# A change to a kernel

A Trainium2 kernel in raw Bass. Each change is traced through the code before it is run; then its result is given, and at the end why.

## The inputs

The reference program's inputs, by name, type and shape:

~~~text
L0_attn_x: float32 [4, 256, 256]
L0_attn_w_qkv: float32 [256, 768]
L0_attn_q_scale: float32 [16]
L0_attn_k_scale: float32 [16]
L0_attn_norm1_w: float32 [256]
L0_attn_norm2_w: float32 [256]
L0_attn_gg_w1: float32 [256, 64]
L0_attn_gg_w2: float32 [64, 1]
L0_attn_w_o: float32 [256, 256]
L0_attn_mem_w1: float32 [256, 1024]
L0_attn_mem_w2: float32 [1024, 256]
L0_attn_ffn_w1: float32 [256, 682]
L0_attn_ffn_w3: float32 [256, 682]
L0_attn_ffn_w2: float32 [682, 256]
L0_ffn_W_up: float32 [256, 256]
L0_ffn_W_down: float32 [256, 256]
L0_ffn_W_gate: float32 [8, 256]
L0_ffn_W_expert: float32 [256, 256]
L1_attn_W_DKV_w: float32 [64, 256]
L1_attn_W_DKV_b: float32 [64]
L1_attn_W_UK_w: float32 [2048, 64]
L1_attn_W_UK_b: float32 [2048]
L1_attn_W_UV_w: float32 [2048, 64]
L1_attn_W_UV_b: float32 [2048]
L1_attn_W_KR_w: float32 [64, 128]
L1_attn_W_KR_b: float32 [64]
L1_attn_W_DQ_w: float32 [192, 256]
L1_attn_W_DQ_b: float32 [192]
L1_attn_W_UQ_w: float32 [2048, 192]
L1_attn_W_UQ_b: float32 [2048]
L1_attn_W_QR_w: float32 [64, 128]
L1_attn_W_QR_b: float32 [64]
L1_attn_W_O_w: float32 [256, 2048]
L1_attn_W_O_b: float32 [256]
L1_ffn_gate_w: float32 [16, 256]
L1_ffn_w1: float32 [16, 352, 256]
L1_ffn_w2: float32 [16, 256, 176]
L1_ffn_shared_w1: float32 [704, 256]
L1_ffn_shared_w2: float32 [256, 352]
~~~

## The kernel

This version passes the check below. Parts that the changes do not touch are left out, as marked.

~~~python
from contextlib import ExitStack
import numpy as np
import concourse.bass as bass
from concourse import mybir
F32 = mybir.dt.float32
R32 = mybir.dt.float32r
BF16 = mybir.dt.bfloat16
I32 = mybir.dt.int32
ALU = mybir.AluOpType
ACT = mybir.ActivationFunctionType
AX_X = mybir.AxisListType.X
T = 1024
NT = T // 128
SLOT = 832
NRAW = 3
NPART = 4
NMORE = 3
LAG = 5
NEG = -1.0e30
SM_OFF = {}
_at = 0
for _name, _n in (("ident", 128), ("cos", 32), ("sin", 32), ("qs", 16), ("ks", 16), ("dk", 2), ("dq", 2),
# ... lines 23 to 25 left out
SM_N = _at
CHUNKS = [("qkv0", 832, True), ("qkv1", 832, True)]
# ... lines 28 to 35 left out
CH_OFF = {}
# ... lines 37 to 40 left out
W_N = _at
class Engine:
    def __init__(self, sem):
        self.sem, self.count, self.todo, self.seen = sem, 0, [], {}
    def wait(self, *tokens):
        for sem, value in tokens:
            if self.seen.get(id(sem), 0) < value:
                self.seen[id(sem)] = value
                self.todo.append(lambda e, s=sem, v=value: e.wait_ge(s, v))
    def op(self, f, *tokens, signal=True):
        self.wait(*tokens)
        if signal:
            self.count += 1
            self.todo.append(lambda e: f(e).then_inc(self.sem, 1))
            return (self.sem, self.count)
        self.todo.append(f)
        return None
    def dma(self, out, in_, sem, value, *tokens):
        self.wait(*tokens)
        self.todo.append(lambda e: e.dma_start(out, in_).then_inc(sem, 16))
        return (sem, value)
    def play(self, e):
        for f in self.todo:
            f(e)
class Slot:
    def __init__(self, *parts):
        self.parts, self.free = parts, ()
class Ring:
    def __init__(self, slots):
        self.slots, self.at = slots, 0
    def take(self):
        s = self.slots[self.at % len(self.slots)]
        self.at += 1
        assert s.free is not None
        free, s.free = s.free, None
        return s, free
def build(nc, x, w, sm, sel, out):
    outer = ExitStack()
    with outer:
        def sb(name, shape, dt=F32, ctx=outer):
            return ctx.enter_context(nc.sbuf_tensor(name, shape, dt))
        def semaphore(name):
            return outer.enter_context(nc.semaphore(name))
        banks = [outer.enter_context(nc.psum_tensor(f"ps{i}", [128, 512], F32)) for i in range(8)]
        bank_free = [()] * 8
        def bank_ring(ids):
            r = Ring([Slot(banks[i]) for i in ids])
            for s, i in zip(r.slots, ids):
                s.free = bank_free[i]
            return r
        def ring_done(r, ids):
            for s, i in zip(r.slots, ids):
                bank_free[i] = s.free
        pe = Engine(semaphore("s_pe"))
        dve = Engine(semaphore("s_dve"))
        act = Engine(semaphore("s_act"))
        pool = Engine(semaphore("s_pool"))
        sp = Engine(semaphore("s_sp"))
        XO = sb("XO", [128, NT, 256])
        X1 = sb("X1", [128, NT, 256])
        NB = sb("NB", [128, NT, 256])
        AO = sb("AO", [128, NT, 256])
        AT = (sb("ATh", [128, 2, T], R32), sb("ATl", [128, 2, T], R32))
        BT = (sb("BTh", [128, 2, T], R32), sb("BTl", [128, 2, T], R32))
        SM = sb("SM", [128, SM_OFF["mask0"][0]])
        sm_ = lambda n: SM[:, SM_OFF[n][0]:SM_OFF[n][1]]
        ident = sm_("ident")
        raws = [(sb(f"wr{i}", [128, SLOT]), semaphore(f"s_w{i}")) for i in range(NRAW)]
        parts = [(sb(f"wh{i}", [128, SLOT], R32), sb(f"wl{i}", [128, SLOT], R32)) for i in range(NPART)]
        NTW = (sb("NTh", [128, 8, 256], R32), sb("NTl", [128, 8, 256], R32))
        MTW = (sb("MTh", [128, 2, 1024], R32), sb("MTl", [128, 2, 1024], R32))
        RTW = (sb("RTh", [128, 2, 16], R32), sb("RTl", [128, 2, 16], R32))
# ... lines 113 to 122 left out
        s_in = semaphore("s_in")
        s_sm = semaphore("s_sm")
        s_out = semaphore("s_out")
        xv = x.rearrange("(t p) d -> p t d", p=128)
        s_x2 = semaphore("s_x2")
# ... lines 128 to 132 left out
        slots = [[b, (), len(CHUNKS)] for b in parts]
        def more_slots(bufs, last, token):
            slots.extend([b, token, index[last]] for b in bufs)
            pump()
# ... lines 137 to 168 left out
        def chunk(name):
            i = index[name]
            if CHUNKS[i][2]:
                hi, lo = slot_of[i][0]
                return hi, lo, split_done[i]
            return raws[i % NRAW][0], None, loaded[i]
        def chunk_done(name, token):
            i = index[name]
            if CHUNKS[i][2]:
                slot_of[i][1:] = [(token,), slot_of[i][2], i]
            else:
                raw_read[i] = token
            pump()
# ... lines 182 to 184 left out
        s_mk = semaphore("s_mk")
        masks = AO[:, :, :].rearrange("p t d -> p (t d)")[:, 0:896]
        t_mk = sp.dma(masks, sm[:, n_early:], s_mk, 16)
        def mm3(o, terms, *tokens, first=True, last=True, skip=False, signal=True):
            n = len(terms)
            pe.wait(*tokens)
            t = None
            for i, ((lh, ll), (rh, rl)) in enumerate(terms):
                for c, (a, b) in enumerate(((lh, rh), (lh, rl), (ll, rh))):
                    fin = i == n - 1 and c == 2
                    t = pe.op(lambda e, a=a, b=b, s=(first and i == 0 and c == 0), p=(last and fin):
                              e.matmul(o, a, b, start=s, stop=p, skip_group_check=skip), signal=fin and signal)
            return t
        def split_from(hi, lo, src, *tokens, scale=None):
            if scale is None:
                a = act.op(lambda e: e.copy(hi, src), *tokens)
                return dve.op(lambda e: e.tensor_tensor(lo, src, hi.bitcast(F32), ALU.subtract), a)
            a = act.op(lambda e: e.activation(hi, src, ACT.Copy, scale=scale), *tokens)
            return dve.op(lambda e: e.scalar_tensor_tensor(out=lo, in0=src, scalar=scale, in1=hi.bitcast(F32),
                                                           op0=ALU.mult, op1=ALU.subtract), a)
        def turn(src, dst, ring, half, ready, free=(), scale=None):
            done = []
            for k in range(2):
# ... lines 208 to 218 left out
            return done[-1]
        def tilemean(src, half, ready):
            for c in range(4):
                t = half * 4 + c
                a = dve.op(lambda e, t=t: e.bn_stats(st[:, t, :], src[:, t, :]), ready[c], signal=True)
                a = dve.op(lambda e, t=t: e.bn_aggr(mv[:, t, :], st[:, t, :]), a)
            return a
        def rsqrt_small(o, i, *tokens):
            n = i.shape[-1]
            return pool.op(lambda e: e.tensor_tensor(o, i, negh[:, 0:n], ALU.pow), t_negh, *tokens)
        def rsqrt_newton(y, v, hx, tmp, *tokens):
            dve.op(lambda e: e.tensor_scalar(hx, v, -0.5, None, ALU.mult), *tokens)
            d = dve.op(lambda e: e.tensor_scalar(y.bitcast(I32), v.bitcast(I32), -0.5, 1597463007.0, ALU.mult, ALU.add))
            for _ in range(3):
                d = dve.op(lambda e: e.tensor_tensor(tmp, y, y, ALU.mult), d)
                d = dve.op(lambda e: e.tensor_tensor(tmp, tmp, hx, ALU.mult), d)
                d = dve.op(lambda e: e.scalar_tensor_tensor(out=y, in0=tmp, scalar=1.5, in1=y, op0=ALU.add,
                                                            op1=ALU.mult), d)
            return d
        def layernorm(src, dst, half, ready, free=()):
            a = tilemean(src, half, ready)
            hs = slice(half * 4, half * 4 + 4)
            a = dve.op(lambda e: e.tensor_scalar(ve[:, hs], mv[:, hs, 1], 1e-5, None, ALU.add), a)
            p = rsqrt_small(rs[:, hs], ve[:, hs], a)
            out_ = []
            for c in range(4):
                t = half * 4 + c
                out_.append(dve.op(lambda e, t=t: e.tensor_scalar(dst[:, t, :], src[:, t, :], mv[:, t, 0:1],
                                   rs[:, t:t + 1], ALU.subtract, ALU.mult), p, *free))
            return out_
        l0 = ExitStack()
        VK = sb("VK", [128, NT, 16 * 33], ctx=l0)
        QKT = sb("QKT", [128, 4, T], ctx=l0)
        KB = [sb("KB0", [128, 8, 256], ctx=l0)]
# ... lines 253 to 266 left out
        CT = sb("CT", [128, 2, 2, 16], ctx=lq)
        ST = sb("ST", [128, 2, 2, 16], ctx=lq)
# ... lines 269 to 333 left out
        def first_norm(half):
            hs = slice(half * 4, half * 4 + 4)
            xn[half] = layernorm(XO, X1, half, [t_x[half]] * 4)
            a = dve.op(lambda e, hs=hs: e.tensor_tensor(v2[:, hs], rs[:, hs], rs[:, hs], ALU.mult))
            a = dve.op(lambda e, hs=hs: e.tensor_tensor(v2[:, hs], v2[:, hs], mv[:, hs, 1], ALU.mult), a)
            a = dve.op(lambda e, hs=hs: e.tensor_scalar(v2[:, hs], v2[:, hs], 1e-6, None, ALU.add), a)
            p = rsqrt_small(r2[:, hs], v2[:, hs], a)
            rd0[half] = [dve.op(lambda e, t=t: e.tensor_scalar(NB[:, t, :], X1[:, t, :], r2[:, t:t + 1], None, ALU.mult), p,
                                xn[half][t % 4]) for t in range(half * 4, half * 4 + 4)]
        def first_turn(half):
            t_h[half] = turn(NB, AT, ring4, half, rd0[half], scale=sm_("nw")[:, 0:2])
# ... lines 345 to 351 left out
        def project(t):
# ... lines 353 to 365 left out
            QK, QS = s1.parts[0], s2.parts[0]
# ... lines 367 to 381 left out
        def head_norms(b):
            cs = slice(b * 64, b * 64 + 64)
            d = dve.op(lambda e: e.tensor_scalar(sso[:, cs], sso[:, cs], 1.0 / 16, 1e-6, ALU.mult, ALU.add), t_sq[2 * b + 1])
            t_rope[2 * b] = t_rope[2 * b + 1] = rsqrt_newton(rq[:, cs], sso[:, cs], hx[:, :], ntmp[:, :], d)
            ag = act.op(lambda e: e.activation(gt[:, 2 * b:2 * b + 2], gz[:, 2 * b:2 * b + 2], ACT.Tanh, scale=0.5),
                        t_gz[2 * b + 1])
            held[("g", b)] = dve.op(lambda e: e.scalar_tensor_tensor(out=gq[:, 2 * b:2 * b + 2], in0=gt[:, 2 * b:2 * b + 2],
                                    scalar=1.0, in1=sm_("dk"), op0=ALU.add, op1=ALU.mult), ag)
        def rotate(t):
# ... lines 391 to 393 left out
            QK, QS, QR = s1.parts[0], s2.parts[0], s3.parts[0]
# ... lines 395 to 409 left out
        def rotated(t):
            tt = t % 2
            s1, s2, s3, dc, pq = held[t]
            QS, QR = s2.parts[0], s3.parts[0]
# ... lines 414 to 454 left out
        ring_done(ring4, (4, 5, 6, 7))
        lq_end = (last_of(pe), last_of(act), last_of(dve), last_of(pool))
        lq.close()
        KB.append(sb("KB1", [128, 8, 256], ctx=l0))
        P0 = [sb(f"P0{i}", [128, 4, 128], ctx=l0) for i in range(2)]
        P1 = [sb(f"P1{i}", [128, 2, 256], ctx=l0) for i in range(3)]
        SS = [sb(f"SS{i}", [128, 512], ctx=l0) for i in range(2)]
        PT = [sb(f"PT{i}", [128, 512], ctx=l0) for i in range(3)]
        t_cb = act.op(lambda e: e.copy(identb[:, :], ident), t_sm)
        t_cb = act.op(lambda e: e.copy(mb0[:, :], masks[:, 0:512]), t_mk)
        t_cb = act.op(lambda e: e.copy(mb1[:, :], masks[:, 512:896]))
        for b in P1:
            t_p1z = pool.op(lambda e, b=b: e.memset(b[:, :, 0:64], 0.0), *lq_end)
        rS, rT, rO, rM = bank_ring((0, 1, 2)), bank_ring((3, 4)), bank_ring((5, 6)), bank_ring((7,))
        pr0 = Ring([Slot(b) for b in P0])
        pr1 = Ring([Slot(b) for b in P1])
        ssr = Ring([Slot(b) for b in SS])
        ptr = Ring([Slot(b) for b in PT])
        for r in (pr0, pr1, ssr, ptr):
            for s in r.slots:
                s.free = lq_end
        mxr = Ring([Slot(mx[:, i, :]) for i in range(6)])
        rcr = Ring([Slot(rc[:, i, :], rg[:, i, :]) for i in range(4)])
        kbr = Ring([Slot(b) for b in KB])
        kbr.slots[1].free = lq_end
        units = []
        for b in range(4):
# ... lines 482 to 487 left out
        def make_kb(b, g):
            s, fr = kbr.take()
            for h in range(8):
                eng = dve if h % 2 else pool
                tk = eng.op(lambda e, h=h, s=s: e.tensor_scalar(
                    s.parts[0][:, h, :], QKT[:, 2 + g, b * 256:(b + 1) * 256], sm_("mh")[:, h:h + 1], 0.0,
                    ALU.mult, ALU.add), t_qkt[2 * b], t_qkt[2 * b + 1], *fr)
                if h == 6:
                    tp = tk
            kb_now[(b, g)] = (s, (tp, tk))
        def scores(u):
            b, g, qt, h0, nh = u
            kb, tk = kb_now[(b, g)]
            s, fr = rS.take()
            bk = s.parts[0]
            n = 512 if qt == 0 else 384
            cols = slice(0, 128) if qt == 0 else slice(64, 256)
            pe.op(lambda e: e.matmul(bk[:, 0:n], QKT[:, g, b * 256 + qt * 128:b * 256 + qt * 128 + 128],
                                     kb.parts[0][:, h0:h0 + nh, cols], start=True, stop=False), *tk, *fr, signal=False)
            p = pe.op(lambda e: e.matmul(bk[:, 0:n], identb[:, :], (mb0 if qt == 0 else mb1)[:, :], start=False,
                                         stop=True), t_cb)
            if h0 + nh == 8 and qt == 1:
                kb.free = (p,)
            sm1, fm = mxr.take()
            m = sm1.parts[0]
            v = bk[:, 0:n].rearrange("p (h k) -> p h k", h=nh)
            d1 = dve.op(lambda e: e.tensor_reduce(m[:, 0:nh], v, AX_X, ALU.max), p, *fm)
            s2, f2 = ssr.take()
            d2 = dve.op(lambda e: e.tensor_tensor(s2.parts[0][:, 0:n].rearrange("p (h k) -> p h k", h=nh), v,
                                                  m[:, 0:nh].unsqueeze(2).to_broadcast([128, nh, n // nh]),
                                                  ALU.subtract), d1, *f2)
            s.free = (d2,)
            sm1.free = (d2,)
            s3, f3 = (pr0 if qt == 0 else pr1).take()
            dst = s3.parts[0][:, :, :] if qt == 0 else s3.parts[0][:, :, 64:256]
            a = act.op(lambda e: e.activation(dst, s2.parts[0][:, 0:n].rearrange("p (h k) -> p h k", h=nh), ACT.Exp),
                       d2, *f3)
            s2.free = (a,)
            return s3, a
        def turns(u, s3, a):
            b, g, qt, h0, nh = u
            s, fr = rT.take()
            bk = s.parts[0]
            pf = s3.parts[0][:, :, :].rearrange("p h k -> p (h k)")
            for c in range(4):
                p = pe.op(lambda e, c=c: e.transpose(bk[:, c * 128:(c + 1) * 128], pf[:, c * 128:(c + 1) * 128], ident),
                          a, t_p1z, *fr, signal=c == 3)
            s3.free = (p,)
            s4, f4 = ptr.take()
            a = act.op(lambda e: e.copy(s4.parts[0][:, :], bk[:, :]), p, *f4)
            s.free = (a,)
            return s4, a
        obank = {}
        def weigh(u, s4, a):
            b, g, qt, h0, nh = u
            t = 2 * b + qt
            if h0 == 0:
                obank[(b, g, qt)] = rO.take()
            so, fo = obank[(b, g, qt)]
            bk = so.parts[0]
            for i in range(nh):
                h = h0 + i
                o = bk[:, h * 33:(h + 1) * 33]
                H = 8 * g + h
                if qt == 0:
                    p = pe.op(lambda e, o=o, i=i, H=H: e.matmul(o, s4.parts[0][:, i * 128:(i + 1) * 128], vk4[:, t, H, :],
                              start=True, stop=True), a, t_v[t], t_ones, t_vk[t], *fo, signal=i == nh - 1)
                else:
                    for k in range(2):
                        p = pe.op(lambda e, o=o, i=i, k=k, H=H: e.matmul(
                            o, s4.parts[0][:, (2 * i + k) * 128:(2 * i + k + 1) * 128], vk4[:, t - 1 + k, H, :],
                            start=k == 0, stop=k == 1), a, t_v[t], t_ones, t_vk[t], *fo,
                            signal=i == nh - 1 and k == 1)
            s4.free = (p,)
            if h0 + nh < 8:
                return
            o3 = bk[:, 0:264].rearrange("p (h e) -> p h e", h=8)
            sr, fr = rcr.take()
            c1, c2 = sr.parts
            d = dve.op(lambda e: e.reciprocal(c1, o3[:, :, 32]), p, *fr)
            d1 = dve.op(lambda e: e.tensor_scalar(c2, c1, sm_("dq")[:, qt:qt + 1], None, ALU.mult), d)
            hd = slice(g * 128, g * 128 + 128)
            d2 = dve.op(lambda e: e.tensor_tensor(AO[:, t, hd].rearrange("p (h d) -> p h d", d=16), o3[:, :, 0:16],
# ... lines 571 to 578 left out
        def o_project(t, ring):
            hi, lo, tw = chunk("wo")
            s, fr = ring.take()
            b = s.parts[0]
            ts_ = slice(t * 128, (t + 1) * 128)
            p = mm3(b[:, 0:256], [((BT[0][:, k, ts_], BT[1][:, k, ts_]), (hi[:, k * 256:k * 256 + 256], lo[:, k * 256:k * 256 + 256]))
                                  for k in range(2)], tw, t_at[t // 4], *fr)
            t_ow[t] = act.op(lambda e: e.copy(AO[:, t, :], b[:, 0:256]), p)
            s.free = (t_ow[t],)
            if t == NT - 1:
                chunk_done("wo", p)
        def turn_qm(half, ring):
            t_qm[half] = turn(NB, AT, ring, half, t_ao[half * 4:half * 4 + 4])
        def turn_at(half, ring):
            t_at[half] = turn(AO, BT, ring, half, t_ao[half * 4:half * 4 + 4])
        fill = {29: lambda: turn_qm(0, rM), 31: lambda: turn_at(0, rM)}
        for t in range(4):
            fill[33 + 2 * t] = lambda t=t: o_project(t, rM)
        make_kb(0, 0)
        s_out_, t_out_ = {}, {}
        n = len(units)
        for i in range(n + 3):
            if 0 <= i - 2 < n:
                t_out_[i - 2] = turns(units[i - 2], *s_out_[i - 2])
            if i < n:
                if i % 6 == 3 and i // 6 + 1 < 8:
                    j = i // 6 + 1
                    make_kb(j // 2, j % 2)
# ... lines 607 to 609 left out
            if i in fill:
                fill[i]()
        ring_done(rS, (0, 1, 2))
        ring_done(rT, (3, 4))
        ring_done(rO, (5, 6))
        ring_done(rM, (7,))
        l0_end = (last_of(pe), last_of(act), last_of(dve), last_of(pool))
        l0.close()
        mlp = ExitStack()
        T1 = [sb(f"T1{i}", [128, 512], ctx=mlp) for i in range(2)]
        T2 = [sb(f"T2{i}", [128, 512], ctx=mlp) for i in range(2)]
        HH = [(sb(f"HHh{i}", [128, 512], R32, ctx=mlp), sb(f"HHl{i}", [128, 512], R32, ctx=mlp)) for i in range(3)]
        t1r = Ring([Slot(b) for b in T1])
        t2r = Ring([Slot(b) for b in T2])
        hr = Ring([Slot(*b) for b in HH])
        for r in (t1r, t2r, hr):
            for s in r.slots:
                s.free = l0_end
        more_slots([(sb(f"xh{i}", [128, SLOT], R32, ctx=mlp), sb(f"xl{i}", [128, SLOT], R32, ctx=mlp)) for i in range(NMORE)],
                   "down", l0_end)
        def run_mlp(names, gated, ring, xin, ready, before=(), after=lambda half: (), combine=None, lag=LAG, wait_for=1, at={}):
            n = len(names)
            yfree = [bank_free[i] for i in range(4)]
            pend, pieces, tail = [], list(before), {}
            ytok = [None] * NT
            def down(j, half, hslot, th):
                hi, lo, _ = chunk(names[j])
                o = 512 if gated else 256
                for c in range(4):
                    t = half * 4 + c
                    tk = mm3(ybank(t), [((hslot.parts[0][:, c * 128:(c + 1) * 128], hslot.parts[1][:, c * 128:(c + 1) * 128]),
                                         (hi[:, o:o + 256], lo[:, o:o + 256]))], th, *(yfree[t // 2] if j == 0 else ()),
                             first=(j == 0 and t % 2 == 0), last=j == n - 1, skip=True, signal=c == 3 or j == n - 1)
                    ytok[t] = tk
                hslot.free = (tk,)
# ... lines 645 to 650 left out
            def step(j, half):
# ... lines 652 to 654 left out
                got = []
                cc = combine is not None and j >= 3
                if cc:
                    sc, fc = ring.take()
                    pc = combine(sc.parts[0], j - 3, sl, *fc)
                for part in range(2 if gated else 1):
                    sg, fg = ring.take()
                    o = part * 256
                    pg = mm3(sg.parts[0][:, :], [((hi[:, o + k * 128:o + k * 128 + 128], lo[:, o + k * 128:o + k * 128 + 128]),
                                                  xs[k]) for k in range(2)], tw, ready[half], *fg)
                    got.append((sg, pg))
                s1, f1 = t1r.take()
                s2, f2 = t2r.take()
                A, B = s1.parts[0], s2.parts[0]
# ... lines 669 to 672 left out
                if gated:
                    su, pu = got[1]
                    u = su.parts[0]
                    d = dve.op(lambda e: e.tensor_tensor(B[:, :], A[:, :], u[:, :], ALU.mult), a, pu, *f2)
                    su.free = (d,)
                    s1.free = (d,)
                    if cc:
                        d = dve.op(lambda e, c=sc.parts[0]: e.tensor_tensor(B[:, :], B[:, :], c[:, :], ALU.mult), d, pc)
                        sc.free = (d,)
                else:
                    d = dve.op(lambda e: e.scalar_tensor_tensor(out=B[:, :], in0=A[:, :], scalar=1.0, in1=A[:, :],
                                                                op0=ALU.add, op1=ALU.mult), a, *f2)
                    s1.free = (d,)
                s3, f3 = hr.take()
                th = split_from(s3.parts[0][:, :], s3.parts[1][:, :], B[:, :], d, *f3)
                s2.free = (th,)
                pend.append((j, half, s3, th))
# ... lines 690 to 711 left out
        def ybank(t):
            return banks[t // 2][:, (t % 2) * 256:(t % 2) * 256 + 256]
        ring4 = bank_ring((4, 5, 6, 7))
        turn_qm(1, ring4)
        def second_half():
            turn_at(1, ring4)
            for t in range(4, 8):
                o_project(t, ring4)
        t_x1, t_xo, t_x, t_x2 = [None] * NT, [None] * NT, [None] * NT, [None] * NT
        t_hf, t_hm = [None, None], [None, None]
        def after_mem(half, y):
            def one(t):
                s1, f1 = t1r.take()
                A = s1.parts[0]
                a = act.op(lambda e: e.activation(A[:, 0:256], ybank(t), ACT.Tanh, scale=0.5), y[t | 1], *f1)
                bank_free[t // 2] = (a,)
                d = dve.op(lambda e: e.scalar_tensor_tensor(out=A[:, 0:256], in0=A[:, 0:256], scalar=1.0,
                           in1=AO[:, t, :], op0=ALU.add, op1=ALU.mult), a, t_ow[t])
                d = dve.op(lambda e: e.scalar_tensor_tensor(out=X1[:, t, :], in0=A[:, 0:256], scalar=0.5,
                           in1=X1[:, t, :], op0=ALU.mult, op1=ALU.add), d)
                s1.free = (d,)
                t_x1[t] = d
            def pair(c):
                one(half * 4 + c)
                one(half * 4 + c + 1)
            def norm():
                hs = slice(half * 4, half * 4 + 4)
                a = tilemean(X1, half, t_x1[half * 4:half * 4 + 4])
                a = dve.op(lambda e: e.tensor_tensor(v2[:, hs], mv[:, hs, 0], mv[:, hs, 0], ALU.mult), a)
                a = dve.op(lambda e: e.scalar_tensor_tensor(out=v2[:, hs], in0=v2[:, hs], scalar=1e-6,
                           in1=mv[:, hs, 1], op0=ALU.add, op1=ALU.add), a)
                p = rsqrt_small(r2[:, hs], v2[:, hs], a)
                norm.rd = [dve.op(lambda e, t=t: e.tensor_scalar(NB[:, t, :], X1[:, t, :], r2[:, t:t + 1], None, ALU.mult),
                                  p, t_qm[1]) for t in range(half * 4, half * 4 + 4)]
            def turned():
                for t in range(half * 4, half * 4 + 4):
                    t_xo[t] = pool.op(lambda e, t=t: e.tensor_tensor(XO[:, t, :], XO[:, t, :], X1[:, t, :], ALU.add),
                                      t_x1[t])
                t_hf[half] = turn(NB, BT, ring4, half, norm.rd, scale=sm_("nw")[:, 2:4])
# ... lines 751 to 754 left out
        def after_ffn(half, y):
            def add():
                for t in range(half * 4, half * 4 + 4):
                    t_x[t] = dve.op(lambda e, t=t: e.tensor_tensor(XO[:, t, :], XO[:, t, :], ybank(t), ALU.add),
                                    y[t | 1], t_xo[t])
                    bank_free[t // 2] = (t_x[t],)
            def norm():
                norm.rd = layernorm(XO, NB, half, t_x[half * 4:half * 4 + 4], free=(t_hf[half],))
            def turned():
                t_hn[half] = turn(NB, AT, ring4, half, norm.rd)
            return [add, norm, turned] + ([lambda: up(0), lambda: expert(0), lambda: ffn_down(0)] if half == 0 else [])
        t_r = [None, None]
        lg = [None] * NT
        t_rw = [None, None]
        t_hl = [None, None]
        def up(half):
            hi, lo, tw = chunk("up")
            sl = slice(half * 512, half * 512 + 512)
            for m in range(2):
                s, fr = ring4.take()
                b = s.parts[0]
                p = mm3(b[:, :], [((hi[:, m * 256 + k * 128:m * 256 + k * 128 + 128], lo[:, m * 256 + k * 128:m * 256 + k * 128 + 128]),
                                   (AT[0][:, k, sl], AT[1][:, k, sl])) for k in range(2)], tw, t_hn[half], *fr)
                a = act.op(lambda e, b=b, m=m: e.activation(BT[0][:, m, sl], b[:, :], ACT.Relu), p)
                d = dve.op(lambda e, b=b, m=m: e.scalar_tensor_tensor(
                    out=BT[1][:, m, sl], in0=b[:, :], scalar=0.0, in1=BT[0][:, m, sl].bitcast(F32), op0=ALU.max,
                    op1=ALU.subtract), a)
                s.free = (d,)
            t_r[half] = d
            if half == 1:
                chunk_done("up", p)
        def expert(half):
            hi, lo, tw = chunk("exp")
            for t in range(half * 4, half * 4 + 4):
                s, fr = ring4.take()
                b = s.parts[0]
                ts_ = slice(t * 128, (t + 1) * 128)
                p = mm3(b[:, 0:264], [((AT[0][:, k, ts_], AT[1][:, k, ts_]), (hi[:, k * 264:k * 264 + 264], lo[:, k * 264:k * 264 + 264]))
                                      for k in range(2)], tw, t_hn[half], *fr)
                d = dve.op(lambda e, b=b, t=t: e.max(top[:, t, :], b[:, 256:264]), p)
                lg[t] = act.op(lambda e, b=b, t=t: e.copy(AO[:, t, :], b[:, 0:256]), d)
                s.free = (lg[t],)
            if half == 1:
                chunk_done("exp", p)
            h = slice(half * 4, half * 4 + 4)
            d = dve.op(lambda e: e.tensor_tensor(e2[:, 0, h], top[:, h, 1], top[:, h, 0], ALU.subtract), d)
            a = act.op(lambda e: e.activation(e2[:, 1, h], e2[:, 0, h], ACT.Exp), d)
            d = dve.op(lambda e: e.tensor_scalar(e2[:, 2, h], e2[:, 1, h], 1.0, None, ALU.add), a)
# ... lines 803 to 805 left out
        def ffn_down(half):
            hi, lo, tw = chunk("down")
            for t in range(half * 4, half * 4 + 4):
                s, fr = ring4.take()
                b = s.parts[0]
                ts_ = slice(t * 128, (t + 1) * 128)
                p = mm3(b[:, 0:256], [((BT[0][:, k, ts_], BT[1][:, k, ts_]), (hi[:, k * 256:k * 256 + 256], lo[:, k * 256:k * 256 + 256]))
                                      for k in range(2)], tw, t_r[half], *fr)
                d = dve.op(lambda e, t=t: e.scalar_tensor_tensor(out=XO[:, t, :], in0=AO[:, t, :], scalar=e2[:, 0, t:t + 1],
# ... lines 815 to 820 left out
        def next_norm(half):
            next_norm.rd = layernorm(XO, NB, half, t_x2[half * 4:half * 4 + 4], free=(t_hn[half],))
        rest = run_mlp([f"ffn{j}" for j in range(6)], True, ring4, BT, t_hf, before=rest, after=after_ffn)
        next_norm(0)
        rd_l = [next_norm.rd, None]
        rest[0]()
        rest[1]()
        t_hl[0] = turn(NB, AT, ring4, 0, rd_l[0])
        mlp_end = (last_of(pe), last_of(act), last_of(dve), last_of(pool))
        mlp.close()
        l1 = ExitStack()
        QH = [(sb(f"QHh{i}", [128, 8, 256], R32, ctx=l1), sb(f"QHl{i}", [128, 8, 256], R32, ctx=l1)) for i in range(2)]
        UT = (sb("UTh", [128, 8, 256], R32, ctx=l1), sb("UTl", [128, 8, 256], R32, ctx=l1))
        CD = (sb("CDh", [128, T], R32, ctx=l1), sb("CDl", [128, T], R32, ctx=l1))
        x1f = X1[:, :, :].rearrange("p t d -> p (t d)")
        aof = AO[:, :, :].rearrange("p t d -> p (t d)")
        CF = x1f[:, 0:1024]
        CN = x1f[:, 1024:1536].rearrange("p (t c) -> p t c", t=NT)
        rr = sb("rr", [128, NT, 16], ctx=l1)
        rrs = sb("rrs", [128, NT, 16], ctx=l1)
        PB = [sb(f"PB{i}", [128, 4, 256], ctx=l1) for i in range(3)]
        PN = [aof[:, i * 512:i * 512 + 512] for i in range(4)]
# ... lines 843 to 845 left out
        SC = float(1.0 / np.sqrt(128.0))
        def latent(half, m, ring):
            hi, lo, tw = chunk("proj")
            sl = slice(half * 512, half * 512 + 512)
            s, fr = ring.take()
            b = s.parts[0]
            p = mm3(b[:, :], [((hi[:, k * 384 + m * 128:k * 384 + m * 128 + 128], lo[:, k * 384 + m * 128:k * 384 + m * 128 + 128]),
                               (AT[0][:, k, sl], AT[1][:, k, sl])) for k in range(2)], tw, t_hl[half], *fr)
            ho, lo2 = (CD[0][:, sl], CD[1][:, sl]) if m == 0 else (BT[0][:, m - 1, sl], BT[1][:, m - 1, sl])
            a = act.op(lambda e: e.activation(ho, b[:, :], ACT.Identity, bias=cb[:, m:m + 1]), p, *mlp_end)
            d = dve.op(lambda e: e.scalar_tensor_tensor(
                out=lo2, in0=b[:, :], scalar=cb[:, m:m + 1], in1=ho.bitcast(F32), op0=ALU.add, op1=ALU.subtract), a)
            if m == 0:
                d = dve.op(lambda e: e.tensor_scalar(CF[:, sl], b[:, :], cb[:, 0:1], None, ALU.add))
                t_c[half] = d
            s.free = (d,)
            t_cq[half] = d
            if half == 1 and m == 2:
                chunk_done("proj", p)
        def latent_rest(half, ring):
            s, fr = ring.take()
            b = s.parts[0]
            for c in range(4):
                p = pe.op(lambda e, c=c: e.transpose(b[:, c * 64:c * 64 + 64],
                          CF[0:64, half * 512 + c * 128:half * 512 + (c + 1) * 128], ident[0:64, 0:64]), t_c[half], *fr)
            hs = slice(half * 4, half * 4 + 4)
            for c in range(4):
                t = half * 4 + c
                ts_ = slice(t * 128, (t + 1) * 128)
                p = mm3(b[:, 256 + c * 16:256 + (c + 1) * 16], [((BT[0][:, k, ts_], BT[1][:, k, ts_]),
                        (RTW[0][:, k, :], RTW[1][:, k, :])) for k in range(2)], t_cq[half], fuse.done)
            t_cn[half] = act.op(lambda e: e.copy(CN[:, hs, :], b[:, 0:256].rearrange("p (t c) -> p t c", c=64)), p)
            a = dve.op(lambda e: e.tensor_copy(rr[:, hs, :], b[:, 256:320].rearrange("p (t h) -> p t h", h=16)), t_cn[half])
            t_rr[half] = dve.op(lambda e: e.tensor_scalar(rrs[:, hs, :], rr[:, hs, :], SC, None, ALU.mult), a)
            s.free = (a,)
        rS = bank_ring((0, 1, 2, 3))
        pbr = Ring([Slot(b) for b in PB])
        pnr = Ring([Slot(b) for b in PN])
        smr = Ring([Slot(sml[:, i, :]) for i in range(4)])
        qhr = Ring([Slot(*q) for q in QH])
        for r in (pbr, smr, qhr):
            for s in r.slots:
                s.free = mlp_end
        qh = {}
        tq = {}
        def latent_q(b, j2, ring=None):
            if j2 == 0:
                qh[b] = qhr.take()
            sq, fq = qh[b]
            s, fr = (ring or rM).take()
            bk = s.parts[0]
            bs_ = slice(b * 256, b * 256 + 256)
            for i in range(2):
                j = 2 * j2 + i
                p = mm3(bk[:, i * 256:i * 256 + 256], [((MTW[0][:, k, j * 128:j * 128 + 128], MTW[1][:, k, j * 128:j * 128 + 128]),
                        (BT[0][:, k, bs_], BT[1][:, k, bs_])) for k in range(2)], t_cq[b // 2], fuse.done, *fr)
            t = split_from(sq.parts[0][:, 2 * j2:2 * j2 + 2, :].rearrange("p j n -> p (j n)"),
                           sq.parts[1][:, 2 * j2:2 * j2 + 2, :].rearrange("p j n -> p (j n)"), bk[:, :], p, *fq)
            s.free = (t,)
            tq[(b, j2)] = t
        def l1_scores(b, j):
            sq, _ = qh[b]
            got = []
            for i in range(2):
                o = 64 * i
                s, fr = rS.take()
                bk = s.parts[0]
                kv = [c[o:o + 64, b * 256:b * 256 + 256] for c in CD]
                for qt in range(2):
                    p = mm3(bk[:, qt * 256:qt * 256 + 256], [(tuple(q[o:o + 64, j, qt * 128:qt * 128 + 128] for q in sq.parts), kv)],
                            tq[(b, j // 2)], t_c[b // 2], *fr)
                got.append((s, bk[:, :].rearrange("p (q k) -> p q k", q=2), p))
            if j == 7:
                sq.free = (p,)
            return got
        def l1_exp(b, j, got):
            ss, fs = smr.take()
            m = ss.parts[0]
            m4 = lambda c: m[:, 4 * c:4 * c + 4]
            for i, (_, v, p) in enumerate(got):
                d = dve.op(lambda e, i=i, v=v: e.tensor_reduce(m[:, 2 * i:2 * i + 2], v, AX_X, ALU.max), p, *fs)
            rv, rsv = (a[:, 2 * b:2 * b + 2, 2 * j:2 * j + 2].rearrange("p t h -> p h t") for a in (rr, rrs))
            m3 = lambda c: m4(c).rearrange("p (h t) -> p h t", h=2)
            d = dve.op(lambda e: e.tensor_tensor(m3(1), m3(0), rv, ALU.add), d, t_rr[b // 2])
            d = dve.op(lambda e: e.scalar_tensor_tensor(out=m3(2), in0=m3(1), scalar=-SC, in1=rsv, op0=ALU.mult,
                                                        op1=ALU.add), d)
            sp_, fp = pbr.take()
            P = sp_.parts[0]
            for i, (s, v, _) in enumerate(got):
                for qt in range(2):
                    c = 2 * i + qt
                    a = act.op(lambda e, c=c, qt=qt, v=v: e.activation(P[:, c, :], v[:, qt, :], ACT.Exp, bias=m[:, 8 + c:9 + c],
                                                                       scale=SC, accum_out=m[:, 12 + c:13 + c]), d, *fp)
                s.free = (a,)
            return ss, sp_, a
        def l1_norm(ss, sp_, a):
            m, P = ss.parts[0], sp_.parts[0]
            d = dve.op(lambda e: e.reciprocal(m[:, 16:20], m[:, 12:16]), a)
            ready = []
            for c in range(4):
                t = pool.op(lambda e, c=c: e.tensor_scalar(P[:, c, :], P[:, c, :], m[:, 16 + c:17 + c], 1.0, ALU.mult,
                                                           ALU.mult), d)
                if c % 2:
                    ready.append(t)
            ss.free = (t,)
            return sp_, ready
        def l1_turns(b, j, sp_, ready):
            P = sp_.parts[0]
            got = []
            for i in range(2):
                s, fr = rT.take()
                bk = s.parts[0]
                for kc in range(2):
                    for qt in range(2):
                        p = pe.op(lambda e, kc=kc, qt=qt, bk=bk, i=i: e.transpose(
                            bk[:, kc * 256 + qt * 128:kc * 256 + qt * 128 + 128],
                            P[:, 2 * i + qt, kc * 128:kc * 128 + 128], ident), ready[i], *fr, signal=kc == 1 and qt == 1)
                s4, f4 = pnr.take()
                a = act.op(lambda e, s4=s4, bk=bk: e.copy(s4.parts[0], bk[:, :]), p, *f4)
                s.free = (a,)
                got.append((s4, a))
            sp_.free = (p,)
            return got
        ut_free = [mlp_end]
        ut_tok = {}
        def l1_weigh(b, j, got):
            s, fr = rU.take()
            bk = s.parts[0]
            for i, (s4, a) in enumerate(got):
                o = 64 * i
                for kc in range(2):
                    p = pe.op(lambda e, kc=kc, o=o, s4=s4: e.matmul(bk[o:o + 64, 0:256], CN[:, 2 * b + kc, :],
                              s4.parts[0][:, kc * 256:kc * 256 + 256], start=kc == 0, stop=kc == 1),
                              a, t_cn[b // 2], *fr, signal=kc == 1)
                s4.free = (p,)
            return s, p
        def l1_keep(b, j, s, p):
            ut_tok[b] = split_from(UT[0][:, j, :], UT[1][:, j, :], s.parts[0][:, 0:256], p, *ut_free[0])
            s.free = (ut_tok[b],)
        t_x3 = [None] * NT
        def l1_out(b):
            s, fr = rM.take()
            bk = s.parts[0]
            for qt in range(2):
                qs_ = slice(qt * 128, qt * 128 + 128)
                p = mm3(bk[:, qt * 256:qt * 256 + 256], [((UT[0][:, j, qs_], UT[1][:, j, qs_]),
                        (NTW[0][:, j, :], NTW[1][:, j, :])) for j in range(8)], ut_tok[b], *fr)
            ut_free[0] = (p,)
            v = XO[:, 2 * b:2 * b + 2, :]
            d = dve.op(lambda e: e.tensor_tensor(v, v, bk[:, :].rearrange("p (t n) -> p t n", t=2), ALU.add), p)
            s.free = (d,)
            t_x3[2 * b] = t_x3[2 * b + 1] = dve.op(lambda e: e.tensor_tensor(
                v, v, bout[:, :].unsqueeze(1).to_broadcast([128, 2, 256]), ALU.add), d, fuse.bias)
        t_h4 = [None, None]
        rd4 = [None, None]
        def last_norm(half):
            rd4[half] = layernorm(XO, NB, half, t_x3[half * 4:half * 4 + 4], free=(t_hl[half],))
        def last_turn(half, ring):
            t_h4[half] = turn(NB, AT, ring, half, rd4[half], free=(t_cq[1],))
        latent(0, 0, rS)
        rest[2]()
        latent(0, 1, rS)
        latent(0, 2, rS)
        up(1)
        latent_rest(0, rS)
        expert(1)
        latent_q(0, 0, rS)
        ffn_down(1)
        next_norm(1)
        rd_l[1] = next_norm.rd
        latent_q(0, 1, rS)
        ring_done(ring4, (4, 5, 6, 7))
        rT, rU, rM = bank_ring((4, 5)), bank_ring((6,)), bank_ring((7,))
        for s in pnr.slots:
            s.free = (last_of(dve),)
        def turn1(k):
            s, fr = rM.take()
            bk = s.parts[0]
            for c in range(4):
                t = pe.op(lambda e, c=c: e.transpose(bk[:, c * 128:(c + 1) * 128], NB[:, 4 + c, k * 128:(k + 1) * 128],
                                                     ident), rd_l[1][c], *fr, signal=c == 3)
            t_hl[1] = split_from(AT[0][:, k, 512:1024], AT[1][:, k, 512:1024], bk[:, :], t)
            s.free = (t_hl[1],)
        fill = {(0, 0): [lambda: latent_q(0, 2)], (0, 1): [lambda: latent_q(0, 3)], (0, 2): [lambda: turn1(0)],
                (0, 3): [lambda: turn1(1)], (0, 4): [lambda: latent(1, 0, rM)],
                (0, 5): [lambda: latent(1, 1, rM)], (0, 6): [lambda: latent(1, 2, rM)],
                (0, 7): [lambda: latent_rest(1, rM)],
                (2, 5): [lambda: last_norm(0)], (2, 7): [lambda: last_turn(0, rM)]}
        for b in range(3):
            for j2 in range(4):
                fill.setdefault((b, 4 + j2), []).append(lambda b=b, j2=j2: latent_q(b + 1, j2))
        us = [(b, j) for b in range(4) for j in range(8)]
        n1 = len(us)
        so_, to_ = {}, {}
        for i in range(n1 + 6):
            if 0 <= i - 3 < n1:
                to_[i - 3] = l1_turns(*us[i - 3], *so_[i - 3])
            if 0 <= i - 4 < n1:
                to_[i - 4] = l1_weigh(*us[i - 4], to_[i - 4])
            if 0 <= i - 1 < n1:
                so_[i - 1] = l1_norm(*l1_exp(*us[i - 1], so_[i - 1]))
            if 0 <= i - 5 < n1 and us[i - 5][1] == 7:
                l1_out(us[i - 5][0])
            if 0 <= i - 4 < n1:
                l1_keep(*us[i - 4], *to_[i - 4])
            if i < n1:
                for f in fill.get(us[i], ()):
                    f()
                so_[i] = l1_scores(*us[i])
        ring_done(rS, (0, 1, 2, 3))
        ring_done(rT, (4, 5))
        ring_done(rU, (6,))
        ring_done(rM, (7,))
        l1_end = (last_of(pe), last_of(act), last_of(dve), last_of(pool))
        l1.close()
        m1 = ExitStack()
        T1 = [sb(f"U1{i}", [128, 512], ctx=m1) for i in range(2)]
        T2 = [sb(f"U2{i}", [128, 512], ctx=m1) for i in range(3)]
        HH = [(sb(f"VVh{i}", [128, 512], R32, ctx=m1), sb(f"VVl{i}", [128, 512], R32, ctx=m1)) for i in range(3)]
        SELf = sb("SELf", [32, 22 * 128], ctx=m1)
        SELr = sb("SELr", [32, 22 * 128], R32, ctx=m1)
        CTr = sb("CTr", [32, T], R32, ctx=m1)
        pr = sb("pr", [128, NT, 24], ctx=m1)
        rp = sb("rp", [128, NT, 24], ctx=m1)
        tp8 = sb("tp8", [128, NT, 8], ctx=m1)
        nm = sb("nm", [128, 4, NT], ctx=m1)
        chr_ = sb("chr", [128, NT, 16], R32, ctx=m1)
        cl = sb("cl", [128, NT, 32], ctx=m1)
        t1r = Ring([Slot(b) for b in T1])
        t2r = Ring([Slot(b) for b in T2])
        hr = Ring([Slot(*b) for b in HH])
        for r in (t1r, t2r, hr):
            for s in r.slots:
                s.free = l1_end
        s_sel = semaphore("s_sel")
        t_sel = sp.dma(SELf[:, :], sel, s_sel, 16, *l1_end)
        t_sel = pool.op(lambda e: e.tensor_scalar(SELr[:, :], SELf[:, :], 1.0, 0.0, ALU.mult, ALU.add), t_sel)
        ring4 = bank_ring((4, 5, 6, 7))
        t_ct = [None, None]
        t_pad = dve.op(lambda e: e.memset(pr[:, :, 16:24], -1.0), *l1_end)
        gates = {}
        def gate(half):
            hi, lo, tw = chunk("gate")
            s, fr = ring4.take()
            for c in range(4):
                ts_ = slice((half * 4 + c) * 128, (half * 4 + c + 1) * 128)
                p = mm3(s.parts[0][:, c * 16:(c + 1) * 16], [((AT[0][:, k, ts_], AT[1][:, k, ts_]),
                        (hi[:, k * 16:k * 16 + 16], lo[:, k * 16:k * 16 + 16])) for k in range(2)], tw, t_h4[half], *fr)
            if half == 1:
                chunk_done("gate", p)
            g3 = s.parts[0][:, 0:64].rearrange("p (t h) -> p t h", h=16)
            hs = slice(half * 4, half * 4 + 4)
            d = dve.op(lambda e: e.tensor_reduce(nm[:, 0, hs], g3, AX_X, ALU.max), p)
            d = dve.op(lambda e: e.tensor_tensor(pr[:, hs, 0:16], g3, nm[:, 0, hs].unsqueeze(2).to_broadcast([128, 4, 16]),
                                                 ALU.subtract), d)
            s.free = (d,)
            gates[half] = act.op(lambda e: e.activation(pr[:, hs, 0:16], pr[:, hs, 0:16], ACT.Exp), d)
        def route(half):
# ... lines 1104 to 1117 left out
            gates[half] = dve.op(lambda e: e.tensor_tensor(cl[:, hs, 16:32], cl[:, hs, 16:32], chr_[:, hs, :].bitcast(F32),
                                                           ALU.subtract), d)
        def spread(half):
            s, fr = ring4.take()
            for c in range(4):
                p = pe.op(lambda e, c=c: e.transpose(s.parts[0][0:32, c * 128:(c + 1) * 128],
                          cl[:, half * 4 + c, :], ident), gates[half], *fr)
            t_ct[half] = act.op(lambda e: e.copy(CTr[:, half * 512:half * 512 + 512], s.parts[0][0:32, :]), p)
            s.free = (t_ct[half],)
        def combine(b, j, sl, *fr):
            return pe.op(lambda e: e.matmul(b[:, :], SELr[:, j * 128:(j + 1) * 128], CTr[:, sl], start=True, stop=True),
                         t_sel, t_ct[sl.start // 512], *fr)
        ov = out.rearrange("(t p) d -> p t d", p=128)
        sent = []
        def after_moe(half, y):
            def one(c):
                t = half * 4 + c
                d = dve.op(lambda e: e.tensor_tensor(XO[:, t, :], XO[:, t, :], ybank(t), ALU.add), y[t | 1])
                sent.append(sp.dma(ov[:, t, :], XO[:, t, :], s_out, 16 * len(sent) + 16, d))
            return [lambda c=c: one(c) for c in range(4)]
        last_norm(1)
        gate(0)
        last_turn(1, ring4)
        route(0)
        rest = run_mlp([f"moe{j}" for j in range(25)], True, ring4, AT, t_h4, after=after_moe, combine=combine, lag=2,
                       before=[lambda: gate(1)], at={(1, 0): lambda: route(1), (2, 0): lambda: spread(0),
                                                     (0, 1): lambda: spread(1)})
# ... lines 1145 to 1148 left out
        with nc.Block() as block:
            @block.sync
            def _(e):
                sp.play(e)
            @block.tensor
            def _(e):
                pe.play(e)
            @block.vector
            def _(e):
                dve.play(e)
            @block.scalar
            def _(e):
                act.play(e)
            @block.gpsimd
            def _(e):
                pool.play(e)
def last_of(engine):
    return (engine.sem, engine.count)
def _layout(i):
    f = np.float32
    a = {k: np.asarray(v) for k, v in i.items()}
    def kmajor(m):
        return m.reshape(-1, 128, m.shape[-1]).transpose(1, 0, 2).reshape(128, -1)
    def pad(m, n, axis):
        w = [(0, 0)] * m.ndim
        w[axis] = (0, n - m.shape[axis])
        return np.pad(m, w)
# ... lines 1176 to 1203 left out
    s1 = a["L1_ffn_shared_w1"].T
    sg, su, sd = pad(s1[:, 0:352], 384, 1), pad(s1[:, 352:704], 384, 1), pad(a["L1_ffn_shared_w2"].T, 384, 0)
    g, u, dn = np.concatenate([sg, g], 1), np.concatenate([su, u], 1), np.concatenate([sd, dn], 0)
    for j in range(25):
        s = slice(j * 128, j * 128 + 128)
# ... lines 1209 to 1211 left out
    def put(name, v):
        sm[:, SM_OFF[name][0]:SM_OFF[name][1]] = v
# ... lines 1214 to 1216 left out
    fr = (np.arange(256, dtype=f)[:, None] * inv[None, :]).astype(f).astype(np.float64)
    fr = np.concatenate([fr, fr], 1)
# ... lines 1219 to 1241 left out
    put("mask0", np.tile(m0, (1, 4)))
    put("mask1", np.tile(m1, (1, 2)))
# ... lines 1244 to 1248 left out
def kernel(**inputs):
    import concourse.bacc as _bacc
    from concourse import mybir as _mybir
    from concourse.bass_utils import run_bass_kernel_spmd as _run
    nc = _bacc.Bacc("TRN2", target_bir_lowering=False, num_devices=1)
    arrays = {f"in_{k}": np.ascontiguousarray(v) for k, v in _layout(inputs).items()}
    args = [nc.dram_tensor(k, v.shape, _mybir.dt.from_np(v.dtype), kind="ExternalInput").ap() for k, v in arrays.items()]
    o = nc.dram_tensor("out_dram", (T, 256), F32, kind="ExternalOutput").ap()
    build(nc, *args, o)
    r = _run(nc, [arrays], core_ids=[0])
    return r.results[0]["out_dram"].reshape(4, 256, 256)
~~~

## The check

Each version is built for the chip and then run in the instruction-level simulator with its race detector on. The run must end, and the outputs must be finite and agree with the reference within bounds. A version can fail by a data race, a semaphore race, a deadlock, NaN or inf, wrong values, a read of memory that it has not written, or a refusal by the build. The simulator fills memory that was never written with NaN and refuses most reads of bytes that still belong to an earlier tile.

## Change 1, to the kernel above

~~~diff
--- before.py
+++ after.py
@@ -966,34 +966,36 @@
                 got.append((s4, a))
             sp_.free = (p,)
             return got
-        ut_free = [mlp_end]
-        ut_tok = {}
         def l1_weigh(b, j, got):
             s, fr = rU.take()
             bk = s.parts[0]
             for i, (s4, a) in enumerate(got):
                 o = 64 * i
                 for kc in range(2):
-                    p = pe.op(lambda e, kc=kc, o=o, s4=s4: e.matmul(bk[o:o + 64, 0:256], CN[:, 2 * b + kc, :],
+                    p = pe.op(lambda e, kc=kc, o=o, s4=s4: e.matmul(bk[o:o + 64, :], CN[:, 2 * b + kc, :],
                               s4.parts[0][:, kc * 256:kc * 256 + 256], start=kc == 0, stop=kc == 1),
                               a, t_cn[b // 2], *fr, signal=kc == 1)
                 s4.free = (p,)
             return s, p
-        def l1_keep(b, j, s, p):
-            ut_tok[b] = split_from(UT[0][:, j, :], UT[1][:, j, :], s.parts[0][:, 0:256], p, *ut_free[0])
-            s.free = (ut_tok[b],)
+        def l1_keep_hi(s, p):
+            su, fr = utr.take()
+            return s, su, act.op(lambda e: e.copy(su.parts[0], s.parts[0]), p, *fr)
+        def l1_keep_lo(s, su, a):
+            s.free = (dve.op(lambda e: e.tensor_tensor(su.parts[1], s.parts[0], su.parts[0].bitcast(F32), ALU.subtract), a),)
+            return su, s.free[0]
         t_x3 = [None] * NT
-        def l1_out(b):
-            s, fr = rM.take()
-            bk = s.parts[0]
+        def l1_out(b, j, su, ready):
             for qt in range(2):
                 qs_ = slice(qt * 128, qt * 128 + 128)
-                p = mm3(bk[:, qt * 256:qt * 256 + 256], [((UT[0][:, j, qs_], UT[1][:, j, qs_]),
-                        (NTW[0][:, j, :], NTW[1][:, j, :])) for j in range(8)], ut_tok[b], *fr)
-            ut_free[0] = (p,)
+                p = mm3(banks[7][:, qt * 256:qt * 256 + 256], [((su.parts[0][:, qs_], su.parts[1][:, qs_]),
+                        (NTW[0][:, j, :], NTW[1][:, j, :]))], ready, *(bank_free[7] if j == 0 else ()),
+                        first=j == 0 and qt == 0, last=j == 7, skip=True)
+            su.free = (p,)
+            return p
+        def l1_add(b, p):
             v = XO[:, 2 * b:2 * b + 2, :]
-            d = dve.op(lambda e: e.tensor_tensor(v, v, bk[:, :].rearrange("p (t n) -> p t n", t=2), ALU.add), p)
-            s.free = (d,)
+            d = dve.op(lambda e: e.tensor_tensor(v, v, banks[7][:, :].rearrange("p (t n) -> p t n", t=2), ALU.add), p)
+            bank_free[7] = (d,)
             t_x3[2 * b] = t_x3[2 * b + 1] = dve.op(lambda e: e.tensor_tensor(
                 v, v, bout[:, :].unsqueeze(1).to_broadcast([128, 2, 256]), ALU.add), d, fuse.bias)
         t_h4 = [None, None]
@@ -1015,7 +1017,12 @@
         rd_l[1] = next_norm.rd
         latent_q(0, 1, rS)
         ring_done(ring4, (4, 5, 6, 7))
-        rT, rU, rM = bank_ring((4, 5)), bank_ring((6,)), bank_ring((7,))
+        rT = rM = bank_ring((4, 5))
+        rU = Ring([Slot(banks[6][:, 0:256])])
+        rU.slots[0].free = bank_free[6]
+        utr = Ring([Slot(UT[0][:, i, :], UT[1][:, i, :]) for i in range(8)])
+        for s in utr.slots:
+            s.free = mlp_end
         for s in pnr.slots:
             s.free = (last_of(dve),)
         def turn1(k):
@@ -1030,32 +1037,38 @@
                 (0, 3): [lambda: turn1(1)], (0, 4): [lambda: latent(1, 0, rM)],
                 (0, 5): [lambda: latent(1, 1, rM)], (0, 6): [lambda: latent(1, 2, rM)],
                 (0, 7): [lambda: latent_rest(1, rM)],
-                (2, 5): [lambda: last_norm(0)], (2, 7): [lambda: last_turn(0, rM)]}
+                (2, 6): [lambda: last_norm(0)], (3, 0): [lambda: last_turn(0, rM)]}
         for b in range(3):
             for j2 in range(4):
                 fill.setdefault((b, 4 + j2), []).append(lambda b=b, j2=j2: latent_q(b + 1, j2))
         us = [(b, j) for b in range(4) for j in range(8)]
         n1 = len(us)
         so_, to_ = {}, {}
-        for i in range(n1 + 6):
-            if 0 <= i - 3 < n1:
+        for i in range(n1 + 8):
+            unit = lambda d: 0 <= i - d < n1
+            if unit(3):
                 to_[i - 3] = l1_turns(*us[i - 3], *so_[i - 3])
-            if 0 <= i - 4 < n1:
-                to_[i - 4] = l1_weigh(*us[i - 4], to_[i - 4])
-            if 0 <= i - 1 < n1:
-                so_[i - 1] = l1_norm(*l1_exp(*us[i - 1], so_[i - 1]))
-            if 0 <= i - 5 < n1 and us[i - 5][1] == 7:
-                l1_out(us[i - 5][0])
-            if 0 <= i - 4 < n1:
-                l1_keep(*us[i - 4], *to_[i - 4])
-            if i < n1:
+            if unit(5):
+                to_[i - 5] = l1_keep_hi(*to_[i - 5])
+            if unit(1):
+                so_[i - 1] = l1_exp(*us[i - 1], so_[i - 1])
+            if unit(2):
+                so_[i - 2] = l1_norm(*so_[i - 2])
+            if unit(5):
+                to_[i - 5] = l1_keep_lo(*to_[i - 5])
+            if unit(7) and us[i - 7][1] == 7:
+                l1_add(us[i - 7][0], to_[i - 7])
+            if unit(0):
                 for f in fill.get(us[i], ()):
                     f()
                 so_[i] = l1_scores(*us[i])
+            if unit(4):
+                to_[i - 4] = l1_weigh(*us[i - 4], to_[i - 4])
+            if unit(6):
+                to_[i - 6] = l1_out(*us[i - 6], *to_[i - 6])
         ring_done(rS, (0, 1, 2, 3))
         ring_done(rT, (4, 5))
-        ring_done(rU, (6,))
-        ring_done(rM, (7,))
+        bank_free[6] = rU.slots[0].free
         l1_end = (last_of(pe), last_of(act), last_of(dve), last_of(pool))
         l1.close()
         m1 = ExitStack()
~~~

### Trace

1. The hunks in order.
 - Hunk 1, weigh and keep: the target becomes `bk[o:o + 64, :]`. `l1_keep` splits into `l1_keep_hi` (ACT) and `l1_keep_lo` (DVE), which write slots of a new ring `utr`.
 - Hunk 1, out: `l1_out` handles one `j` and accumulates into `banks[7]`. `l1_add` drains bank 7 into XO. `ut_free` and `ut_tok` are removed.
 - Hunk 2: `rT = rM = bank_ring((4, 5))`; `rU` is one slot, `banks[6][:, 0:256]`; `utr` has 8 slots over UT.
 - Hunk 3: `last_norm(0)` moves to (2,6) and `last_turn(0, rM)` to (3,0). The loop grows to `n1 + 8` trips with a new stage order. The `ring_done` calls for rU and rM are replaced.

2. Shapes and operands of the weigh. `banks[6][:, 0:256]` has 256 columns, so `bk[o:o + 64, :]` is [64, 256]. The moving operand `s4.parts[0][:, kc * 256:kc * 256 + 256]` also has 256 columns, and CN gives 64 stationary columns. With o = 0 and 64 the halves lie in different quadrants, so the second `start` clears only its own. `e.copy(su.parts[0], s.parts[0])` is [128, 256] to [128, 256], from PSUM to SBUF on ACT. The subtract on DVE has one PSUM input and one SBUF input. All are legal.

3. Does the value handed along `to_` match each stage?
 - `l1_turns` leaves a list, and `l1_weigh(*us[i - 4], to_[i - 4])` takes it and returns `(s, p)`.
 - `l1_keep_hi(s, p)` returns `(s, su, token)`, and `l1_keep_lo(s, su, a)` returns `(su, token)`.
 - `l1_out(b, j, su, ready)` returns `p`, and `l1_add(b, p)` takes it.
 - For `so_`, scores leave `got`, exp leaves `(ss, sp_, a)`, norm leaves `(sp_, ready)`, and turns take `(sp_, ready)`.

 Unit 0 has scores at i=0, exp 1, norm 2, turns 3, weigh 4, keep 5, out 6. Every stage reads a value made in an earlier trip, or by `keep_hi` earlier in the same trip.

4. Can the single slot of `rU` trip `assert s.free is not None`? At i=4 unit 0 takes it with `bank_free[6]`. At i=5 `keep_lo` of unit 0 sets `s.free`, and later in that trip weigh takes it for unit 1. At i=20 keep handles unit 15 before weigh handles unit 16. At i=35 weigh takes it for unit 31, and at i=36 `keep_lo` frees it. The PE write waits for the DVE subtract, which waited for the ACT copy, so both reads precede the overwrite.

5. The other rings.
 - `smr` has 4 slots. At trip i exp takes one for unit i-1 while only unit i-2 is outstanding, so the later norm fits.
 - `pbr` has 3. Unit i-1 reuses the slot of unit i-4, and `sp_.free = (p,)` was set at trip i-1.
 - `pnr` has 4 slots, two per unit. Turns of unit i-3 reuse those of unit i-5, freed by weigh at the end of trip i-1.
 - `rS`: `l1_exp(i-1)` frees its pair before `l1_scores(i)`.
 - `utr`: unit 8 takes slot 0 at i=13, and `l1_out` of unit 0 freed it at i=6.

 No take finds None.

6. UT overwrites. `keep_hi` on ACT waits `*fr`, which is the PE token of the final product reading that slot. `keep_lo` on DVE waits for `a`, so it follows the same PE token. For the first eight units `fr` is `mlp_end`, covering the memory that the closed `mlp` stack held. The matmuls in `l1_out` wait `ready`, the DVE token, which also follows the hi copy. UT is written before it is read.

7. Bank 7 accumulation. For j=0, qt=0 the first product has `start=True`. It clears the bits of the whole bank over all four quadrants, since M is 128. For qt=1 `first` is false, its columns have clear bits, and the product overwrites. From j=1 on both halves add. The Trainium skill's PSUM page describes this idiom: `first_mm` only on the first matmul there, with disjoint columns. No other code starts a group in bank 7 meanwhile, because `rM` now owns banks 4 and 5. The eight `j` terms are summed in the old order, so the values stay.

8. Can PE restart bank 7 before it is drained? `l1_out` of unit 7 runs at i=13. At i=14 `l1_add(0, ...)` waits `p` and sets `bank_free[7] = (d,)`. Later in that trip `l1_out` of unit 8 has j=0 and waits `*bank_free[7]`, the new token. The same holds at i=22 and 30. The very first start, at i=6, waits the token that `ring_done(ring4, ...)` stored. While j runs from 1 to 7 no other engine touches the bank. The removed `s.free = (d,)` wait is thus carried by `bank_free[7]`.

9. Does sharing banks 4 and 5 between turns and fills lose a token? `l1_turns` sets `s.free = (a,)` right after each take. `latent_q`, `turn1`, `latent` and `latent_rest` each set it before they return, after their last PSUM reader. `turn` is partly left out, but it ran on the former one-slot `rM`, so its two passes each had to release their slot. Every taker waits for the previous reader of that bank.

10. Are the moved fills given real tokens? `l1_add(1)` comes when i-7 = 15, at i=22, which is unit (2,6). `l1_add` stands above the fills, so `t_x3[0..3]` exist for `last_norm(0)`. `last_turn(0)` at i=24 uses `rd4[0]` and `t_cq[1]`, both set. For the second half `l1_add(2)` is at i=30 and `l1_add(3)` at i=38, inside `range(40)`; `last_norm(1)` follows the loop.

11. Deadlock. Each wait uses a token issued earlier in the Python program. Each engine plays its list in that order, so these operations have one order in which all can run. Moving `l1_weigh` behind `l1_scores` does not change that. The chunk transfers in `pump` are partly left out, but this diff does not alter their calls.

12. NTW has no token in `l1_out`. The earlier `latent_rest(0, rS)` on PE passes `fuse.done`, and waits on that queue hold for later instructions. The body of `fuse` is left out, and the reading of NTW is only later than before.

13. The tail. `bank_free[6] = rU.slots[0].free` is the DVE token of unit 31; `bank_free[7]` is from `l1_add(3)`; `ring_done(rT, (4, 5))` covers the shared ring. `l1_end` takes the PE count after the last signalled `l1_out`, so closing `l1` is safe for UT. No SBUF is added.

14. Weighing. No fault was found in values, order or space. The riskiest new access is the long accumulation in bank 7, restarted per `b`. It is closed by `bank_free[7] = (d,)` being set before the j=0 wait of the same trip. The forecast is that the version passes, with the unseen part of `turn` as the main remainder.

Verdict before the run: it passes the check (chance of passing: 92 in 100).

### Result

The version passed the check.

## Why change 1 passed

A near version failed with a data race:

~~~text
PsumBankConflict: PSUM bank conflict (core 0): PE WRITE(ps6) and the earlier Activation READ(ps6) both use PSUM bank 6, partitions 0-31, and nothing orders them: the earlier instruction is Activation instruction #310 and engine PE is only synchronized with Activation instructions through #309.
Prior Instruction I-7649 : ACT TensorCopy out=[dt.float32r@UTh_set:[[2048, 128], [1, 256]]] in=[dt.float32@ps6_set:[[512, 128], [1, 256]]]  update:S[s_act]++1
[cut]
~~~

From that version to this one:

~~~diff
--- before.py
+++ after.py
@@ -1019,7 +1019,6 @@
         ring_done(ring4, (4, 5, 6, 7))
         rT = rM = bank_ring((4, 5))
-        rU = Ring([Slot(banks[6][:, i * 256:i * 256 + 256]) for i in range(2)])
-        for s in rU.slots:
-            s.free = bank_free[6]
+        rU = Ring([Slot(banks[6][:, 0:256])])
+        rU.slots[0].free = bank_free[6]
         utr = Ring([Slot(UT[0][:, i, :], UT[1][:, i, :]) for i in range(8)])
         for s in utr.slots:
@@ -1070,5 +1069,5 @@
         ring_done(rS, (0, 1, 2, 3))
         ring_done(rT, (4, 5))
-        bank_free[6] = tuple(t for s in rU.slots for t in s.free)
+        bank_free[6] = rU.slots[0].free
         l1_end = (last_of(pe), last_of(act), last_of(dve), last_of(pool))
         l1.close()
~~~

The place most open to failure is bank 6. PE writes it in `l1_weigh`, then ACT reads it in `l1_keep_hi` and DVE in `l1_keep_lo`. The passing version has one slot, `rU = Ring([Slot(banks[6][:, 0:256])])`, so each weigh must take the slot that the previous unit's `keep_lo` freed. That token comes from a DVE subtract that waited for the ACT copy, so PE starts after both reads have ended.

The near version split the same bank into two slots, `banks[6][:, i * 256:i * 256 + 256]`. A weigh could then take one half while the other half's readers were still unordered with it. The message shows this: "PE WRITE(ps6)" against an "Activation READ(ps6)" at partitions 0-31, with PE synchronized only through #309 while the read is #310. The read is the UTh copy of 256 columns, which is `e.copy(su.parts[0], s.parts[0])`. The columns were likely disjoint, but the writer's are not printed.

The deciding rule is in the message and in the Trainium skill's PSUM page: engines must be kept apart by bank and quadrant, not by address.

The trace in hindsight. Step 4 decided it: one slot, freed by the DVE subtract that followed the ACT copy, before the next weigh. Steps 7 and 8 close bank 7 the same way, with `bank_free[7] = (d,)` set before the j=0 wait. Step 14 ranks bank 7 as "the riskiest new access", while the near version failed in bank 6; step 4 had covered that. Step 12 is false where it says that the reading of NTW is "only later than before": the old loop first called `l1_out` at i=12 (`i - 5` = 7), while the new one reads `NTW` for j=0 already at i=6. This did no harm, since the `fuse.done` wait of `latent_rest(0, rS)` stands on PE before the loop in both versions. Steps 9 and 12 lean on the left-out bodies of `turn` and `fuse`, and step 11 sets `pump` aside; the pass settles those doubts for the simulator. A chip run is not run.

To carry over. When a ring's slots are parts of one PSUM bank, check that a write to one slot waits for other engines' reads of the other slots in that bank and quadrant, even at disjoint columns.
